# A change to a kernel

A Trainium2 kernel in raw Bass. Each change is traced through the code before it is run; then its result is given, and at the end why.

## The inputs

The reference program's inputs, by name, type and shape:

~~~text
x: float32 [3125, 128]
src: int32 [100000]
dst: int32 [100000]
edge_attr_64: float32 [100000, 64]
edge_type_16: int32 [100000]
L0_gnn_We1: float32 [320, 32]
L0_gnn_be1: float32 [32]
L0_gnn_We2: float32 [32, 128]
L0_gnn_be2: float32 [128]
L0_gnn_Wn1: float32 [256, 64]
L0_gnn_bn1: float32 [64]
L0_gnn_Wn2: float32 [64, 128]
L0_gnn_bn2: float32 [128]
L1_gnn_W: float32 [128, 128]
L1_gnn_a_src: float32 [4, 32]
L1_gnn_a_tgt: float32 [4, 32]
L2_gnn_W: float32 [128, 128]
L2_gnn_a_left: float32 [16, 8]
L2_gnn_a_right: float32 [16, 8]
L2_gnn_bias: float32 [128]
L3_gnn_bases: float32 [8, 128, 128]
L3_gnn_coefficients: float32 [16, 8]
L3_gnn_w_self: float32 [128, 128]
~~~

## The kernel

This version passes the check below. Parts that the changes do not touch are left out, as marked.

~~~python
import math
from contextlib import ExitStack
from itertools import chain
import concourse.bass as bass
from concourse import mybir
ALU = mybir.AluOpType
ACT = mybir.ActivationFunctionType
AX = mybir.AxisListType
F32 = mybir.dt.float32
I32 = mybir.dt.int32
BF16 = mybir.dt.bfloat16
SP, DVE, ACTE, PEE = mybir.EngineType.SP, mybir.EngineType.DVE, mybir.EngineType.Activation, mybir.EngineType.PE
F16 = mybir.dt.float16
P = 128
N_NODES = 3125
N_BINS = -(-N_NODES // P)
N_ROWS = N_BINS * P
FULL = N_NODES // P
LAST = N_NODES - FULL * P
D = 128
# ... lines 21 to 23 left out
TILES = 4
BLOCK = TILES * P
HALF_TILES = TILES // 2
HALF = HALF_TILES * P
UNROLL = 16
GROUP = 8
WIDE = 2 * GROUP
N_FULL = -(-N_EDGES // HALF)
N_MAIN = -(-N_EDGES // BLOCK)
N_EXTRA = N_BINS - 1
N_BLOCKS = N_MAIN + N_EXTRA // 2
N_HALVES = 2 * N_BLOCKS
# ... lines 36 to 39 left out
N_REL, N_BASES = 16, 8
HID1, HID2 = 32, 64
IN_D = EDGE_D + HID1
# ... lines 43 to 45 left out
WORDS = 1024
N_TILES = N_BLOCKS * TILES
KEY_BIT, INDEX_BIT = 18, 2
LAST_WORD = 0x7F000000
SRC_AT = 12
CHUNK = 5
LEVELS = P.bit_length() - 1
MIXED = IN_TURN = list(range(N_BLOCKS))
def real_halves(o):
    return [h for h in range(2) if o >= N_MAIN or 2 * o + h < N_FULL]
def real_tiles(o):
    return [t for t in range(TILES) if t // HALF_TILES in real_halves(o) and (o < N_MAIN or t % HALF_TILES == 0)]
def half_width(o):
    return P if o >= N_MAIN else HALF
def tile_slice(o):
    tiles = real_tiles(o)
    return slice(0, tiles[-1] + 1, HALF_TILES if o >= N_MAIN else 1)
# ... lines 63 to 85 left out
        self.eng, self.sem, self.n = eng, sem, 0
    def do(self, ins):
        self.n += 1
        ins.then_inc(self.sem, 1)
        self.eng.wait_ge(self.sem, self.n)
# ... lines 91 to 104 left out
    def sem(self, name):
        self.taken.append(self.nc.alloc_semaphore(name=f"{self.tag}_s_{name}"))
        return self.taken[-1]
# ... lines 108 to 207 left out
        ins = v.tensor_single_scalar(p_i[:, bit:bit + 1], p_i[:, 0:1], bit, ALU.logical_shift_right)
# ... lines 209 to 261 left out
def relation_weights(v, g, s_in, s_wall):
    v.wait_ge(s_in, 32)
    per_base = g.coef[:].rearrange("p (r b) -> p r b", b=N_BASES)
    wide, n = [D, 4, D], 0
    for r in range(0, N_REL, 4):
        wall = g.wall[:, r:r + 4, :]
        for b in range(N_BASES):
            ge(v, s_wall, n)
            v.tensor_tensor(g.part[:] if b else wall, g.bases[:, b, :].unsqueeze(1).broadcast_to(wide),
                            per_base[:, r:r + 4, b:b + 1].broadcast_to(wide), ALU.mult).then_inc(s_wall, 1)
            n += 1
            yield
            if b:
                v.wait_ge(s_wall, n)
                v.tensor_tensor(wall, wall, g.part[:], ALU.add).then_inc(s_wall, 1)
                n += 1
                yield
# ... lines 279 to 281 left out
        half = size // 2
# ... lines 283 to 286 left out
        here, there = there, here
# ... lines 288 to 308 left out
    here, there = g.words_in[:].bitcast(F32), g.words[:].bitcast(F32)
# ... lines 310 to 323 left out
def merged_rows(v, g, s_mrg, s_swap):
    here, there = g.words[:].bitcast(F32), g.words_in[:].bitcast(F32)
    scratch = g.H[:].rearrange("p a f -> p (a f)")
    other, turned = scratch[:, 0:WORDS], scratch[:, WORDS:2 * WORDS]
    n = swaps = 0
    for level in range(1, LEVELS + 1):
        for bit in range(level - 1, -1, -1):
            if bit == level - 1:
                own, far = g.sign[:, level:level + 1], g.less_sign[:, level:level + 1]
            else:
                own = far = g.turn_sign[:, bit:bit + 1]
            yield
            yield
            swaps += len(partners(2 ** bit))
            v.wait_ge(s_swap, 16 * swaps)
            v.tensor_scalar(turned, other, far, None, ALU.mult).then_inc(s_mrg, 1)
            n += 1
            v.wait_ge(s_mrg, n)
            v.scalar_tensor_tensor(there, here, own, turned, ALU.mult, ALU.min).then_inc(s_mrg, 1)
            n += 1
            here, there = there, here
        yield
        v.wait_ge(s_mrg, n)
        v.tensor_scalar(there, here, g.sign[:, 0:1], None, ALU.mult).then_inc(s_mrg, 1)
        n += 1
        here, there = there, here
        step = WORDS // 2
        while step:
            yield
            for _ in exchange(v, s_mrg, n, here, there, WORDS, step, False):
                pass
            n += 1
            here, there, step = there, here, step // 2
def swap_rows(sp, g, s_mrg, s_out, s_swap):
    here, there = g.words, g.words_in
# ... lines 359 to 375 left out
SORT_K = N_MAIN // 2
# ... lines 377 to 387 left out
        ins = v.scalar_tensor_tensor(sort.pick[:, a % PICKS, :], sort.rank[:], sort.base[0:SORT_P, a:a + 1],
                                     sort.in_bin[0], ALU.add, ALU.mult)
# ... lines 390 to 392 left out
    for n, half in enumerate(HALVES):
# ... lines 394 to 397 left out
        for n, half in enumerate(HALVES):
# ... lines 399 to 414 left out
def opening(nc, g, args, edges_dram, rec_d_dram):
    with Core(nc, "ord") as c:
        sort = Shared()
# ... lines 418 to 420 left out
        sort.bin_i = c.sb("bin_i", [SORT_P, SORT_J], I32)
        sort.bin_f, hot = c.sb("bin_f", [SORT_P, SORT_J], BF16), c.sb("hot", [SORT_P, SORT_J])
        sort.in_bin = [c.sb(f"in_bin{n}", [SORT_P, SORT_J], BF16)[:] for n in range(4)]
        sort.rank = c.sb("rank", [SORT_P, SORT_J], F16)
        pos_i = c.sb("pos_i", [SORT_P, SORT_J], I32)
        spare = c.sb("spare", [SORT_K, 12 * BLOCK + 1], I32)[:]
# ... lines 427 to 429 left out
        sort.pick = c.sb("pick", [SORT_P, PICKS, SORT_J])
        sort.counts = c.sb("counts", [SORT_P, N_BINS + 1])
        sort.blocks_i = c.sb("blocks_i", [P, N_BINS], I32)
        sort.upto, sort.base, sort.step = (c.sb(n, [P, N_BINS]) for n in ("upto", "base", "step"))
        sort.past, sort.cols = c.sb("past", [N_BINS, EXTRA]), c.sb("cols", [N_BINS, 1])
        sort.blocks, sort.odd, sort.start_f = g.ends, g.odd, c.sb("start_f", [P, N_EXTRA])
        bins_f = c.sb("bins_f", [P, N_HALVES])
# ... lines 437 to 439 left out
        ht, stage = c.sb("ht", [D, N_ROWS]), c.sb("stage", [P, N_BINS, HID1])
        eps = c.sb("eps", [P, 1])
        sort.p_pos, sort.p_total, sort.p_tab = (c.ps(n) for n in ("pos", "total", "tab"))
        sort.p_place = [sort.p_pos, sort.p_tab]
        p_t, p_m = [c.ps(f"t{n}") for n in range(2)], [c.ps(f"m{n}") for n in range(3)]
        sort.p_before = p_t[0]
# ... lines 446 to 451 left out
        turn, s_x = c.sems("turn", 4), c.sems("x", N_BINS // CHUNK)
# ... lines 453 to 542 left out
        def _(v):
# ... lines 544 to 567 left out
            def keep_nodes(n):
                bins = groups[n]
                here, wide = slice(bins[0], bins[-1] + 1), [P, len(bins), IN_D]
# ... lines 571 to 651 left out
        def _(gp):
# ... lines 653 to 663 left out
            with gp.If(unsorted > 0):
# ... lines 665 to 669 left out
                gp.iota(slot_no, pattern=[[1, BLOCK]], base=0, channel_multiplier=0).then_inc(s_slot, 1)
# ... lines 671 to 677 left out
def source_tables(v, ch, g, sort, turn, bins_f, s_cnt):
    v.wait_ge(s_cnt, 1)
    yield from block_tables(v, ch, g, sort, turn, g.bin_s, bins_f, g.start_s)
    yield ch.do(v.tensor_scalar(g.shift_s[:], bins_f[:], float(-P), 1.0 - P, ALU.mult, ALU.add))
THREE = [range(a, min(a + 3, N_BINS)) for a in range(0, N_BINS, 3)]
def span(bins):
    return slice(bins[0], bins[-1] + 1)
class Norm:
    def __init__(self, nc, c, g, layer):
        self.g, self.layer = g, layer
        self.stats, self.mv = c.sb("stats", [P, N_BINS, 6]), c.sb("mv", [P, N_BINS, 2])
        self.eps = c.sb("eps", [P, 1])
        self.s_own, self.s_fin, self.s_var, self.s_std, self.s_rstd, self.s_h = (
            c.sem(n) for n in "own fin var std rstd h".split())
    def begin(self, v):
        g = self.g
        self.ch = Chain(v, self.s_own)
        v.memset(self.eps[:], EPS)
        if self.layer > 1:
# ... lines 697 to 699 left out
            sums = g.acc[:, :, 0:self.heads * (self.f + 1)].rearrange("p a (h f) -> p a h f", h=self.heads)
            self.sums, total = sums, sums[:, :, :, self.f]
            self.ch.do(v.scalar_tensor_tensor(self.den, total, 0.0, total, ALU.is_equal, ALU.add))
            self.ch.do(v.reciprocal(self.den, self.den))
    def residual(self, v, n):
        g, ch, here = self.g, self.ch, span(THREE[n])
        if self.layer == 1:
            for a in THREE[n]:
                ins = v.scalar_tensor_tensor(g.X[:, a, :], g.bn2[:], g.acc[:, a, D:D + 1], g.X[:, a, :],
                                             ALU.mult, ALU.add)
# ... lines 710 to 718 stand in the diff
                                      self.den[:, a, :].unsqueeze(2).broadcast_to([P, self.heads, self.f]), ALU.mult)
            ch.do(ins)
            ch.do(v.tensor_tensor(g.X[:, here, :], g.X[:, here, :], g.TMP[:, here, :], ALU.add))
        v.sem_inc(self.s_fin, 1)
    def scan(self, v, n):
        for a in THREE[n]:
            ins = v.bn_stats(self.stats[:, a, :], self.g.X[:, a, :])
        self.ch.do(ins)
        for a in THREE[n]:
            ins = v.bn_aggr(self.mv[:, a, :], self.stats[:, a, :])
        ins.then_inc(self.s_var, 1)
    def deviation(self, act, n):
        act.wait_ge(self.s_var, n + 1)
        here = span(THREE[n])
        act.activation(self.g.std[:, here], self.mv[:, here, 1], ACT.Sqrt, bias=self.eps[:]).then_inc(self.s_std, 1)
    def scales(self, v, n):
        here = span(THREE[n])
        v.wait_ge(self.s_std, n + 1)
        self.ch.do(v.reciprocal(self.g.var[:, here], self.g.std[:, here]))
        v.scalar_tensor_tensor(self.g.mu[:, here], self.mv[:, here, 0], -1.0, self.g.var[:, here],
                               ALU.mult, ALU.mult).then_inc(self.s_rstd, 1)
    def apply(self, act, n):
        g = self.g
        act.wait_ge(self.s_rstd, n + 1)
        for a in THREE[n]:
            ins = act.activation(g.H[:, a, :], g.X[:, a, :], ACT.Relu, bias=g.mu[:, a:a + 1], scale=g.var[:, a:a + 1])
        ins.then_inc(self.s_h, 1)
    def clear(self, gp):
        for n, bins in enumerate(THREE):
            gp.wait_ge(self.s_fin, n + 1)
            gp.memset(self.g.acc[:, span(bins), :], 0.0)
def turn_three(pe, g, norm, p_t, n, s_tc, s_t):
    pe.wait_ge(norm.s_h, n + 1)
# ... lines 752 to 754 left out
    mm.then_inc(s_t, 1)
def keep_three(act, ht, p_t, n, s_t, s_tc):
    bins = THREE[n]
    act.wait_ge(s_t, n + 1)
    act.copy(ht[:, bins[0] * P:(bins[-1] + 1) * P], p_t[n % len(p_t)][:, 0:len(bins) * P]).then_inc(s_tc, 1)
def attention_nodes(nc, g, layer, tables):
    heads = 4 if layer == 1 else 8
    f, wide = D // heads, D + 2 * heads
    with Core(nc, f"n{layer}") as c:
        norm = Norm(nc, c, g, layer)
        ht, w = c.sb("ht", [D, N_ROWS]), c.sb("w", [D, wide])
        prod = c.sb("prod", [D, 2, heads, f])
        whole = c.sb("stage", [P, N_BINS, tables.shape[-1]])
        stage = whole[:, :, 0:heads * (f + 1)].rearrange("p a (h f) -> p a h f", h=heads)
        p_t, p_m, p_w = [c.ps(f"t{i}") for i in range(2)], [c.ps(f"m{i}") for i in range(2)], c.ps("w")
        s_t, s_tc, s_w, s_wc, s_m, s_mc, s_row, s_one, s_prod = (
# ... lines 771 to 773 left out
        def _(v):
# ... lines 775 to 778 left out
            rows = g.a1 if layer == 1 else g.a2
# ... lines 780 to 834 left out
        def _(sp):
            if layer == 1:
                sp.wait_ge(s_one, 1)
            rows = tables.rearrange("(a n) f -> n a f", a=N_BINS)
# ... lines 839 to 845 left out
def ge(eng, sem, value):
    if isinstance(value, int) and value <= 0:
        return
    eng.wait_ge(sem, value)
AT_ONCE = 4
def halves_of(nc, engine, table, order, most):
# ... lines 852 to 856 left out
    def two(k):
# ... lines 858 to 860 left out
        at = o % AT_ONCE * 2
# ... lines 862 to 874 left out
def gather_stage(gp, offsets, row, table, s_free, s_g, order, ready=None):
# ... lines 876 to 883 left out
def source_of(g, word=0):
# ... lines 885 to 887 left out
    own, more, at = c.sb("own", [P, N_BINS]), c.sb("more", [P, N_EXTRA]), c.sb("at", [P, N_EXTRA])
# ... lines 889 to 897 left out
def edge_mlp(nc, g, args, edge_attr, edges_dram, rec_d_dram):
    with Core(nc, "mlp") as c:
        hot = [c.sb(f"hot{b}", [P, TILES, P]) for b in range(RING)]
# ... lines 901 to 919 left out
        s_loc, s_hot_t, s_q, s_neg, s_ord, s_res, s_src = (
            c.sem(n) for n in "loc hot_t q neg ord res src".split())
# ... lines 922 to 1031 left out
        def _(pe):
# ... lines 1033 to 1041 left out
            def sides(k):
                wide = half_width(MIXED[k])
                return [(n, slice(n * HALF, n * HALF + wide), p_h2[n * HID2:(n + 1) * HID2, 0:wide]) for n in range(2)]
            def firsts(k):
                wide = half_width(MIXED[k])
# ... lines 1047 to 1082 left out
            def mm_nm(k, q, b):
# ... lines 1084 to 1086 left out
                for t in range(2):
                    for n in range(2):
                        if n * HALF_TILES + t not in real_tiles(MIXED[k]):
                            continue
                        rows = slice(n * HID2, (n + 1) * HID2)
# ... lines 1092 to 1105 left out
        def _(v):
# ... lines 1107 to 1125 left out
            def make_hot(k, q, b):
                v.wait_ge(s_loc, k + 1)
                ge(v, s_sum, k - (RING - 1))
                tick(v, s_tick)
                for t in real_tiles(MIXED[k]):
                    ins = v.tensor_scalar(hot[b % RING][:, t, :], g.iota[:],
                                          g.rec_d[:, MIXED[k] * TILES + t, 1:2].bitcast(F32), None, ALU.is_equal)
                ins.then_inc(s_hot, 1)
# ... lines 1134 to 1151 left out
RING = 4
# ... lines 1153 to 1161 left out
def bring_aims(sp, dst, starts, aim, o, s_aim):
    if o >= N_MAIN:
        for h, start in starts(o):
            sp.dma_start(aim[:, h * HALF:h * HALF + P], dst[bass.ds(start, P)].partition_broadcast(P)).then_inc(s_aim, 16)
    else:
        n = min(BLOCK, N_EDGES - o * BLOCK)
        sp.dma_start(aim[:, 0:n], dst[o * BLOCK:o * BLOCK + n].partition_broadcast(P)).then_inc(s_aim, 32)
def add_sum(nc, v, g, bin_of, p_sum, width, ring, s_sum, s_acc, s_tick):
    bins = halves_of(nc, DVE, bin_of, MIXED, N_BINS - 1)
    def fn(k, q, b):
# ... lines 1172 to 1174 left out
        v.wait_ge(s_sum, k + 1)
        for h, a in both:
            ge(v, s_acc, 2 * k + h)
            there = g.acc[:, bass.ds(a, 1), 0:width]
            v.tensor_tensor(there, there, half_sum(bank, h, width).unsqueeze(1), ALU.add).then_inc(s_acc, 3 - len(both) if h == 0 else 1)
    return fn
WORD_RUNS = [(n, min(n + 32, EXTRA)) for n in range(0, EXTRA, 32)]
DECODED_FIRST, DECODE_EVERY = 3, 12
def word_run(g, n):
# ... lines 1184 to 1192 stand in the diff
    at = {SUMMED_AT + CHUNKS * e: e for e in range(EARLY)}
    rest = iter(range(EARLY, N_BLOCKS))
# ... lines 1195 to 1217 stand in the diff
        ht = g.rec_d[:].rearrange("p a w -> p (a w)").bitcast(F32)[:, 0:N_ROWS]
        ring, banks = 3, 4
        stage = c.sb("stage", [P, ring, N_REL * D])
        sort = Shared()
        sort.blocks_i = c.sb("blocks_i", [P, N_BINS], I32)
        sort.blocks, sort.upto, sort.step = (c.sb(n, [P, N_BINS]) for n in ("blocks", "upto", "step"))
        sort.past, sort.cols = c.sb("past", [N_BINS, EXTRA]), c.sb("cols", [N_BINS, 1])
        sort.odd, sort.start_f = c.sb("odd", [P, N_EXTRA]), c.sb("start_f", [P, N_EXTRA])
        bins_f = c.sb("bins_f", [P, N_HALVES])
        hot = [c.sb(f"hot{b}", [P, TILES, P]) for b in range(HOTS)]
# ... lines 1228 to 1242 stand in the diff
        bank = [p_acc[:, n * 512:(n + 1) * 512] for n in range(len(fours))]
        p_m, p_t, sort.p_total, sort.p_pos = bank[0:banks], bank[4:5], bank[5], bank[6]
        s_v, s_t, s_tc, s_w, s_wc, s_m, s_mc, s_ma, s_cnt, s_in, s_row, s_node_i, s_early, s_tabs = (
# ... lines 1246 to 1253 stand in the diff
        def decoded(o):
# ... lines 1255 to 1275 stand in the diff
                if bins[0] < last:
                    sp.dma_start(out[bins[0] * P:last * P, :].rearrange("(a b) f -> b a f", b=P),
                                 g.X[:, bins[0]:last, :]).then_inc(s_o, 16)
            sp.dma_start(out[FULL * P:N_NODES, :], g.X[0:LAST, FULL, :]).then_inc(s_o, 16)
            sp.wait_ge(s_o, 16 * len(fours))
            sp.wait_ge(s_row, 48)
        @block.gpsimd
        def _(gp):
# ... lines 1284 to 1289 stand in the diff
                                          bass.IndirectOffsetOnAxis(node_i[:, at:at + 1], axis=0)).then_inc(s_early, 16)
            for n in range(ring):
                gp.wait_ge(s_out[n], 16 * len(range(n, N_BINS, ring)))
            for r, o in enumerate(REST):
                if r >= UNROLL:
                    gp.wait_ge(s_sum, ORDER.index(REST[r - UNROLL]) + 1)
                gp.wait_ge(s_ix, decoded(o))
                for t in real_tiles(o):
                    at = o * TILES + t
                    gp.indirect_dma_start(row[r % UNROLL][:, t, :], None, tables,
                                          bass.IndirectOffsetOnAxis(g.index[:, at:at + 1], axis=0)
# ... lines 1301 to 1310 stand in the diff
                for part in range(4):
# ... lines 1312 to 1321 stand in the diff
            starts = starts_of(nc, ACTE, g.start_s)
            for o in range(N_MAIN, N_BLOCKS):
                for h, start in starts(o):
# ... lines 1325 to 1335 stand in the diff
            pe.matmul(sort.p_total[:, 0:N_BINS], g.ones[0:SORT_P, :], g.counts[:], start=True, stop=True).then_inc(s_cnt, 1)
            turn_three(pe, g, norm, p_t, 0, s_tc, s_t)
            pe.wait_ge(s_wc, 1)
            def product(a, part):
                if a:
                    vector = by_vector(a - 1, part)
                    pe.wait_ge(s_mc if vector else s_ma, copies(vector, a - 1, part))
# ... lines 1343 to 1345 left out
            for a in range(N_BINS):
                pe.wait_ge(s_tc, a // 3 + 1)
                for part in range(4):
                    product(a, part)
                if a % 3 == 1 and a // 3 + 1 < len(THREE):
                    turn_three(pe, g, norm, p_t, a // 3 + 1, s_tc, s_t)
                if a == TURNS_AT:
                    table_turns(pe, g, sort, turn)
                if a == SUMS_AT:
                    table_sums(pe, g, sort, turn)
# ... lines 1356 to 1362 stand in the diff
            rest_bins, early_bins = (halves_of(nc, PEE, g.bin_s, ORDER, N_BINS - 1) for _ in range(2))
            def mm_sum(k):
                o = ORDER[k]
                both = (early_bins if o < EARLY else rest_bins)(k)
                pe.wait_ge(s_hot, k + 1)
                if o < EARLY:
                    pe.wait_ge(s_part, (CHUNKS - 1) * (o + 1))
                    here = early[o]
                else:
                    r = o - EARLY
                    pe.wait_ge(s_g[r % UNROLL], landed(REST, r))
# ... lines 1374 to 1379 left out
                mm.then_inc(s_sum, 1)
            def chunk(n):
                e, i = divmod(n, CHUNKS)
                if i == 0:
                    pe.wait_ge(s_early, 16 * TILES * (e + 1))
                    ge(pe, s_part, (CHUNKS - 1) * e)
                    for t in range(TILES):
                        mm = pe.transpose(p_x[:, t * P:(t + 1) * P], early[e][:, t, :], g.ident[:])
                else:
                    t, side = divmod(i - 1, 2)
                    pe.wait_ge(s_turned, e + 1)
                    ge(pe, s_part, (CHUNKS - 1) * e + i - 1)
                    mm = pe.matmul(p_x[:], turned[:, e % 2, t * P:(t + 1) * P],
                                   bases[:, 4 * side:4 * side + 4, :].rearrange("i b o -> i (b o)"), start=True, stop=True)
# ... lines 1394 to 1399 stand in the diff
        def _(v):
            ch = Chain(v, s_v)
# ... lines 1402 to 1428 stand in the diff
                        v.wait_ge(s_m, banks * a + part + 1)
                        if first and a >= ring:
# ... lines 1431 to 1441 stand in the diff
                    v.wait_ge(s_word[-1], 16 * N_EXTRA)
                    halves, tiles = slice(EXTRA, N_HALVES), slice(HALF_TILES * EXTRA, HALF_TILES * N_HALVES, HALF_TILES)
                    each = 1
                else:
                    v.wait_ge(s_word[n], 16)
                    halves, each = slice(*WORD_RUNS[n]), HALF_TILES
                    tiles = slice(HALF_TILES * halves.start, HALF_TILES * halves.stop)
                v.tensor_scalar(g.index[:, tiles], g.word[:, tiles], INDEX_BIT, 0xFFFF, ALU.logical_shift_right,
                                ALU.bitwise_and).then_inc(s_ix, 1)
                v.tensor_single_scalar(number[:, tiles], g.word[:, tiles], KEY_BIT, ALU.logical_shift_right).then_inc(s_node, 1)
                v.wait_ge(s_node, i + 1)
                wide = [P, halves.stop - halves.start, each]
# ... lines 1454 to 1475 stand in the diff
                    share, part = g.mixes[:, e * TILES + t, b:b + 1], p_x[:, j * D:(j + 1) * D]
                    if b == 0:
                        ins = v.tensor_scalar(there, part, share, None, ALU.mult)
                    else:
                        ins = v.scalar_tensor_tensor(there, part, share, there, ALU.mult, ALU.add)
                    if j < 3:
                        mixed.do(ins)
                ins.then_inc(s_part, 1)
# ... lines 1484 to 1494 stand in the diff
            for bins in fours:
                here = span(bins)
                v.tensor_tensor(g.X[:, here, :], g.X[:, here, :], p_acc[:, bins[0] * D:(bins[-1] + 1) * D].rearrange(
                    "p (a f) -> p a f", f=D), ALU.add).then_inc(s_sums, 1)
def three_parts(v, ch, parts, rest, x):
    ch.do(v.tensor_copy(parts[:, :, 0, :], x))
    ch.do(v.tensor_tensor(rest, x, parts[:, :, 0, :], ALU.subtract))
# ... lines 1502 to 1504 left out
def softmax_sum(nc, g, args):
    H, f = 4, D // 4
    W = H * (f + 1)
    ROW = W + H
    LANES = GROUP * H
    cells = [P, GROUP, TILES, H]
    with Core(nc, "gat") as c:
        rows = c.sb("row", [P, WIDE, TILES, ROW])
        aim = [c.sb(f"aim{b}", [P, BLOCK], I32) for b in range(RING)]
        hot_t = [c.sb(f"hot_t{b}", [P, BLOCK], BF16) for b in range(RING)]
        hot = [c.sb(f"hot{b}", [P, TILES, P]) for b in range(4)]
        gap = [c.sb(f"gap{b}", [P, TILES, P]) for b in range(2)]
        tgt = [c.sb(f"tgt{b}", [P, 2, 3 * H], BF16) for b in range(WIDE)]
        parts, rest = c.sb("parts", [P, N_BINS, 3, H], BF16), c.sb("rest", [P, N_BINS, H])
        s_split, s_term, s_twice, s_begun, s_least, s_old = (c.sem(n) for n in "split term twice begun least old".split())
        raw, low, score, less = (c.sb(n, [P, 2, TILES, GROUP, H]) for n in "raw low score less".split())
        local = c.sb("local", [P, 2, TILES, GROUP, H])
# ... lines 1522 to 1524 left out
        sums = c.sb("sums", [P, 2, 2 * GROUP, ROW])
        most = g.H[:].rearrange("p a f -> p (a f)")[:, 0:(N_HALVES + 1) * H].rearrange("p (n h) -> p n h", h=H)
# ... lines 1527 to 1529 left out
        p_t, p_wgt, p_fade = c.ps("t"), c.ps("wgt"), c.ps("fade")
# ... lines 1531 to 1535 left out
        s_g, s_aim, s_tick = c.sems("g", WIDE), c.sems("aim", RING), c.sem("tick")
# ... lines 1537 to 1574 left out
        def _(act):
# ... lines 1576 to 1604 left out
            def measure_gap(k, q, b):
                ge(act, s_hot, k - 1)
                tick(act, s_tick)
                for t in real_tiles(k):
                    ins = act.activation(gap[b % 2][:, t, :], g.iota[:], ACT.Square, scale=-1.0,
                                         bias=g.rec_d[:, bass.ds(k * TILES + t, 1), 1].bitcast(F32))
                ins.then_inc(s_gap, 1)
            def make_hot(k, q, b):
                act.wait_ge(s_gap, k + 1)
                ge(act, s_sum, k - 3)
                act.activation(hot[b % 4][:], gap[b % 2][:], ACT.Relu, scale=-1.0, bias=1.0).then_inc(s_hot, 1)
            def keep_sum(k, q, b):
                act.wait_ge(s_sum, k + 1)
                ge(act, s_acc, 2 * (k - (WIDE - 1)))
                at = b % GROUP * 2
                act.copy(sums[:, side(b), at:at + 2, :], p_sum[b % 2][:].rearrange("p (h w) -> p h w", h=2)[:, :, 0:ROW]).then_inc(s_kept, 1)
            def begin_extra(k, n, b, q):
                if k - (GROUP - 1) <= N_MAIN <= k:
                    act.wait_ge(s_most, known(n) + 1)
                    for at in range(0, N_EXTRA, 2 * AT_ONCE):
# ... lines 1625 to 1627 left out
                        for j, end in enumerate(ends, at):
                            ins = act.activation(begun[:, j:j + 1, :], most[:, bass.ds(end, 1), :], ACT.Relu,
                                                 scale=fresh[:, j:j + 1])
# ... lines 1631 to 1638 left out
        def _(pe):
# ... lines 1640 to 1661 left out
            def back(k, n, b, q):
                ge(pe, s_wgt, n)
                pe.wait_ge(s_top, n + 1)
                for side_at, lane_from in enumerate((lane_top, lane_mark)):
                    for t in range(TILES):
                        at = (side_at * TILES + t) * LANES
# ... lines 1668 to 1681 left out
        def _(v):
# ... lines 1683 to 1717 left out
            def tops(k, n, b, q):
                v.wait_ge(s_laned, n + 1)
                ge(v, s_back, n)
                joined, node, far = (x.rearrange("l (h e) -> l h e", h=2) for x in (same[:, 0:BLOCK], lane_loc, p_loc[0:LANES, :]))
# ... lines 1722 to 1736 left out
            def message(k, q, b):
                v.wait_ge(s_wgt, 2 * q + side(b) + 1)
                part = rows[:, b, :, 0:W].rearrange("p t (h f) -> p t h f", h=H)
# ... lines 1740 to 1746 left out
            def fades(k, n, b, q):
# ... lines 1748 to 1768 left out
                v.tensor_tensor(old, most[:, here, :], keep.unsqueeze(2).broadcast_to([P, 2 * GROUP, H]), ALU.mult).then_inc(s_old, 1)
# ... lines 1770 to 1777 left out
            def scale(k, n, b, q):
# ... lines 1779 to 1781 left out
                part = sums[:, side(b), :, 0:W].rearrange("p i (h f) -> p i h f", h=H)
                v.tensor_tensor(part, part, fade[:, side(b), 1].unsqueeze(3).broadcast_to([P, 2 * GROUP, H, f + 1]),
                                ALU.mult).then_inc(s_scaled, 1)
            bins = halves_of(nc, DVE, g.bin_d, IN_TURN, N_BINS - 1)
            def add(k, q, b):
# ... lines 1787 to 1790 left out
                for h, a in both:
# ... lines 1792 to 1794 left out
                    there = g.acc[:, bass.ds(a, 1), 0:W]
                    split = there.rearrange("p a (h f) -> p (a h) f", h=H)
                    v.tensor_tensor(kept.rearrange("p (h f) -> p h f", h=H), split,
                                    fade[:, side(b), 0, i].unsqueeze(2).broadcast_to([P, H, f + 1]),
                                    ALU.mult).then_inc(s_mul, last)
                    v.wait_ge(s_mul, n + 1)
                    v.tensor_tensor(there, kept.unsqueeze(1), sums[:, side(b), i, 0:W].unsqueeze(1), ALU.add).then_inc(s_acc, last)
# ... lines 1802 to 1807 stand in the diff
    with Core(nc, "att") as c:
        hot = [c.sb(f"hot{b}", [P, TILES, P]) for b in range(UNROLL)]
        row = [c.sb(f"row{b}", [P, TILES, heads, f + 1]) for b in range(UNROLL)]
        hot_t = [c.sb(f"hot_t{b}", [P, BLOCK]) for b in range(2)]
        tgt = [c.sb(f"tgt{b}", [P, 2, T]) for b in range(UNROLL)]
        val = [c.sb(f"val{b}", [P, TILES, heads]) for b in range(UNROLL)]
        p_hot = [c.ps(f"hot{b}") for b in range(2)]
        p_t = [c.ps(f"t{b}") for b in range(2)]
        p_sum = [c.ps(f"sum{b}") for b in range(2)]
        p_iota, p_wgt = c.ps("iota"), c.ps("wgt")
        iota, wgt = p_iota[:, 0:P], p_wgt[:, 0:TILES * heads].rearrange("p (t h) -> p t h", t=TILES)
        s_g, s_tick = c.sems("g", UNROLL), c.sem("tick")
        (s_hot, s_turn, s_turned, s_tgt, s_t, s_read, s_val, s_wgt, s_msg, s_sum, s_acc) = (
            c.sem(n) for n in "hot turn turned tgt t read val wgt msg sum acc".split())
        s_mrg, s_out, s_swap, s_iota, s_in, s_wall = (c.sem(n) for n in "mrg out swap iota in wall".split())
        g.bases, g.coef = c.sb("bases", [D, N_BASES, D]), c.sb("coef", [P, N_REL * N_BASES])
        g.part = c.sb("part", [D, 4, D])
# ... lines 1825 to 1827 left out
        def _(sp):
            sp.dma_start(g.bases[:], args["bases"].rearrange("b i o -> i b o")).then_inc(s_in, 16)
            sp.dma_start(g.coef[:], args["coefficients"].rearrange("r b -> (r b)").partition_broadcast(P)
                         ).then_inc(s_in, 16)
# ... lines 1832 to 1836 left out
        def _(act):
# ... lines 1838 to 1844 left out
            def turned(k, q, b):
                act.wait_ge(s_turn, k + 1)
                ge(act, s_t, k - 1)
                act.copy(hot_t[b % 2][:], p_hot[b % 2][:]).then_inc(s_turned, 1)
# ... lines 1849 to 1855 left out
        def _(pe):
            def turn(k, q, b):
# ... lines 1858 to 1862 left out
            def take(k, q, b):
                ge(pe, s_read, k - 1)
                pe.wait_ge(s_turned, k + 1)
# ... lines 1866 to 1869 left out
                mm.then_inc(s_t, 1)
            def mm_sum(k, q, b):
# ... lines 1872 to 1877 left out
                mm.then_inc(s_sum, 1)
            pipeline(pe, [(3, take), (1, turn), (5, mm_sum)])
        @block.vector
        def _(v):
            v.tensor_copy(iota, g.iota[:]).then_inc(s_iota, 1)
            v.wait_ge(s_iota, 1)
            def make_hot(k, q, b):
                ge(v, s_sum, k - (UNROLL - 1))
                v.tensor_tensor(hot[b][:], iota.unsqueeze(1).broadcast_to([P, TILES, P]), rec_f(g.rec_d, MIXED[k]),
                                ALU.is_equal).then_inc(s_hot, 1)
            def score(k, q, b):
                v.wait_ge(s_g[b], landed(MIXED, k))
                v.wait_ge(s_t, k + 1)
# ... lines 1891 to 1893 left out
                there = p_t[b % 2][:, 0:TILES * T].rearrange("p (t w) -> p t w", t=TILES)[:, here]
                v.tensor_tensor(x, row[b][:, here, :, f], there, ALU.add).then_inc(s_read, 1)
                v.wait_ge(s_read, k + 1)
                v.scalar_tensor_tensor(x, x, 0.2, x, ALU.mult, ALU.max).then_inc(s_val, 1)
            def message(k, q, b):
                v.wait_ge(s_wgt, k + 1)
                here = tile_slice(MIXED[k])
                v.tensor_copy(row[b][:, here, :, f], wgt[:, here])
                for t in real_tiles(MIXED[k]):
                    ins = v.tensor_tensor(row[b][:, t, :, 0:f], row[b][:, t, :, 0:f],
                                          wgt[:, t, :].unsqueeze(2).broadcast_to([P, heads, f]), ALU.mult)
# ... lines 1905 to 1911 stand in the diff
        def sb(name, shape, dt=F32):
            return ctx.enter_context(nc.sbuf_tensor(name, shape, dt))
        def dram(name, shape, dt=F32):
            return nc.dram_tensor(name, shape, dt).ap()
        g.ident, g.ones, g.earlier = sb("ident", [P, P]), sb("ones", [P, P]), sb("earlier", [P, P])
        g.iota, g.iota_blocks = sb("iota", [P, P]), sb("iota_blocks", [P, N_HALVES])
        g.rec_d = sb("rec_d", [P, HALF_TILES * N_HALVES, DW], I32)
        g.bin_d, g.bin_s = sb("bin_d", [1, N_HALVES], I32), sb("bin_s", [1, N_HALVES], I32)
        rec_d_dram = dram("rec_d_dram", [N_POS, DW], I32)
        g.words_dram = dram("words_dram", [P * WORDS], I32)
        g.words = sb("words", [P, WORDS], I32)
        g.words_in = sb("words_in", [P, WORDS], I32)
        g.word, g.index = g.words[:, 0:HALF_TILES * N_HALVES], g.words_in[:, 0:HALF_TILES * N_HALVES]
        g.sign, g.less_sign, g.turn_sign = sb("sign", [P, LEVELS + 1]), sb("less_sign", [P, LEVELS + 1]), sb("turn_sign", [P, LEVELS])
        g.start_s, g.shift_s = sb("start_s", [1, N_EXTRA], I32), sb("shift_s", [P, N_HALVES])
        g.iota_p, g.node, g.keep = sb("iota_p", [P, 1]), sb("node", [P, N_HALVES]), sb("keep", [P, N_HALVES])
# ... lines 1928 to 1933 left out
        g.X = sb("X", [P, N_BINS, D])
# ... lines 1935 to 1939 left out
        g.a1, g.a2, g.bias2 = sb("a1", [P, 2, D]), sb("a2", [P, 2, D]), sb("bias2", [P, D])
        constants(nc, g)
        g.p_i, g.counts = sb("p_i", [P, LEVELS], I32), sb("counts_s", [SORT_P, N_BINS])
        g.H, g.TMP = sb("H", [P, N_BINS, D]), sb("TMP", [P, N_BINS, D])
        g.mu, g.var, g.std = (sb(n, [P, N_BINS]) for n in ("mu", "var", "std"))
        g.acc = sb("acc", [P, N_BINS, 136])
# ... lines 1946 to 1970 left out
    arrays, args = {}, {}
# ... lines 1972 to 1974 left out
        args[short] = nc.dram_tensor(f"in_{name}", a.shape, _mybir.dt.from_np(a.dtype), kind="ExternalInput").ap()
# ... lines 1976 to 1979 left out
~~~

## The check

Each version is built for the chip and then run in the instruction-level simulator with its race detector on. The run must end, and the outputs must be finite and agree with the reference within bounds. A version can fail by a data race, a semaphore race, a deadlock, NaN or inf, wrong values, a read of memory that it has not written, or a refusal by the build. The simulator fills memory that was never written with NaN and refuses most reads of bytes that still belong to an earlier tile. The race detector takes semaphore waits and drains, with what follows from them, as order. Queue order serves between TensorE's matmuls and transposes, except in the row-tile case below; on another engine it does not order a compute instruction's write after an earlier compute instruction's read, whatever the distance. It also counts as data races, when nothing orders them, two engines on one PSUM bank and 32-partition quadrant, reads included; two matmuls from different row tiles of one tiling mode into one bank and quadrant; and two Pool instructions in which different Q7 cores both read or both write the same 16 partitions, the cores being counted from each operand's start partition. A wait on an engine's compute instruction covers its earlier compute instructions. Most reads of SBUF or PSUM bytes last written under another tensor's name are refused, padding included.

## Change 1, to the kernel above

~~~diff
--- before.py
+++ after.py
@@ -710,9 +710,6 @@
             ch.do(ins)
             ch.do(v.tensor_tensor(g.X[:, here, :], g.X[:, here, :], g.acc[:, here, 0:D], ALU.add))
         else:
-            if self.layer == 3:
-                v.tensor_tensor(g.X[:, here, :], g.X[:, here, :],
-                                g.bias2[:].unsqueeze(1).broadcast_to([P, len(THREE[n]), D]), ALU.add)
             for a in THREE[n]:
                 ins = v.tensor_tensor(g.TMP[:, a, :].rearrange("p (h f) -> p h f", h=self.heads),
                                       self.sums[:, a, :, 0:self.f],
@@ -1184,9 +1181,10 @@
     first, last = WORD_RUNS[n]
     return (g.word[:, HALF_TILES * first:HALF_TILES * last].rearrange("p (k t) -> p k t", t=HALF_TILES),
             g.words_dram[first * HALF:last * HALF].rearrange("(k p t) -> p k t", p=P, t=HALF_TILES))
-EARLY = 12
+EARLY = 16
 CHUNKS = 9
 CHUNKS_AT, TAKEN_AT, SUMMED_AT = 2, 6, 16
+FOR_NORM = 4
 TURNS_AT, SUMS_AT = 12, 15
 HOTS = 8
 def source_order():
@@ -1195,23 +1193,25 @@
     return [at[k] if k in at else next(rest) for k in range(N_BLOCKS)]
 ORDER, REST = source_order(), list(range(EARLY, N_BLOCKS))
 def by_vector(a, part):
-    return part == 3 or part == 1 and a >= len(THREE) - 2
+    return a >= FOR_NORM and part % 2 == 1
 def copies(vector, a, part):
     return sum(by_vector(*divmod(n, 4)) == vector for n in range(4 * a + part + 1))
-def early_coefs(v, ch, g, spare, kind_i, kind, coef, s_in):
-    wide = [P, EARLY * TILES, N_REL]
-    one, prod = (spare[:, n].rearrange("p (t r) -> p t r", r=N_REL) for n in range(2))
-    word = g.word[:, 0:EARLY * TILES]
-    yield ch.do(v.tensor_scalar(kind_i[:], word, INDEX_BIT, N_REL - 1, ALU.logical_shift_right, ALU.bitwise_and))
-    yield ch.do(v.tensor_copy(kind[:], kind_i[:]))
-    yield ch.do(v.tensor_single_scalar(kind[:], kind[:], 1.0, ALU.add))
-    yield ch.do(v.tensor_tensor(one, g.iota[:, 0:N_REL].unsqueeze(1).broadcast_to(wide),
-                                kind[:].unsqueeze(2).broadcast_to(wide), ALU.is_equal))
+def early_coefs(v, ch, g, one, prod, kind_i, kind, coef, s_in):
+    word, most = g.word[:, 0:EARLY * TILES], EARLY * TILES // 2
+    wide = [P, most, N_REL]
+    one, prod = (x.rearrange("p (t r) -> p t r", r=N_REL) for x in (one, prod))
+    per_base = coef[:].rearrange("p (r b) -> p b r", b=N_BASES)
+    ch.do(v.tensor_scalar(kind_i[:], word, INDEX_BIT, N_REL - 1, ALU.logical_shift_right, ALU.bitwise_and))
+    ch.do(v.tensor_copy(kind[:], kind_i[:]))
+    ch.do(v.tensor_single_scalar(kind[:], kind[:], 1.0, ALU.add))
     v.wait_ge(s_in, 32)
-    per_base = coef[:].rearrange("p (r b) -> p b r", b=N_BASES)
-    for b in range(N_BASES):
-        yield ch.do(v.tensor_tensor(prod, one, per_base[:, b].unsqueeze(1).broadcast_to(wide), ALU.mult))
-        yield ch.do(v.tensor_reduce(g.mixes[:, :, b], prod, AX.X, ALU.add))
+    for n in range(2):
+        here = slice(n * most, (n + 1) * most)
+        ch.do(v.tensor_tensor(one, g.iota[:, 0:N_REL].unsqueeze(1).broadcast_to(wide),
+                              kind[:, here].unsqueeze(2).broadcast_to(wide), ALU.is_equal))
+        for b in range(N_BASES):
+            ch.do(v.tensor_tensor(prod, one, per_base[:, b].unsqueeze(1).broadcast_to(wide), ALU.mult))
+            ch.do(v.tensor_reduce(g.mixes[:, here, b], prod, AX.X, ALU.add))
 def relation(nc, g, args, tables, out):
     with Core(nc, "rel") as c:
         norm = Norm(nc, c, g, 3)
@@ -1228,15 +1228,14 @@
         number, local = c.sb("number", [P, HALF_TILES * N_HALVES], I32), c.sb("local", [P, HALF_TILES * N_HALVES])
         rows = c.sb("row", [P, UNROLL, TILES, D])
         row = [rows[:, b] for b in range(UNROLL)]
-        spare = rows[:, 0:4].rearrange("p (n b) t f -> p n (b t f)", n=2)[:, :, 0:EARLY * TILES * N_REL]
         bases, coef = c.sb("bases", [D, N_BASES, D]), c.sb("coef", [P, N_REL * N_BASES])
         turned = c.sb("turned", [D, 2, BLOCK])
         kind_i, kind = c.sb("kind_i", [P, EARLY * TILES], I32), c.sb("kind", [P, EARLY * TILES])
         node_i = c.sb("node_i", [P, EARLY * TILES], I32)
         g.mixes = c.sb("mixes", [P, EARLY * TILES, N_BASES])
-        homes = [g.TMP[:].rearrange("p a f -> p (a f)"), g.acc[:].rearrange("p a f -> p (a f)")]
-        half = EARLY // 2
-        early = [homes[o // half][:, o % half * BLOCK:(o % half + 1) * BLOCK].rearrange("p (t f) -> p t f", t=TILES)
+        homes = [home[:].rearrange("p a f -> p (a f)") for home in (g.TMP, g.acc, g.H)]
+        each = N_ROWS // BLOCK
+        early = [homes[o // each][:, o % each * BLOCK:(o % each + 1) * BLOCK].rearrange("p (t f) -> p t f", t=TILES)
                  for o in range(EARLY)]
         fours = [range(a, min(a + 4, N_BINS)) for a in range(0, N_BINS, 4)]
         p_acc, p_x = c.ps("acc", (P, len(fours) * 4 * D)), c.ps("x")
@@ -1246,8 +1245,8 @@
             c.sem(n) for n in "v t tc w wc m mc ma cnt in row node_i early tabs".split())
         s_out, turn = c.sems("out", ring), c.sems("turn", 4)
         s_g, s_word = c.sems("g", UNROLL), c.sems("word", len(WORD_RUNS) + 1)
-        s_ix, s_hot, s_sum, s_node, s_loc, s_sums, s_o, s_chunk, s_turned, s_part, s_mix = (
-            c.sem(n) for n in "ix hot sum node loc sums o chunk turned part mix".split())
+        s_ix, s_gap, s_hot, s_sum, s_node, s_loc, s_sums, s_o, s_chunk, s_turned, s_part, s_mix = (
+            c.sem(n) for n in "ix gap hot sum node loc sums o chunk turned part mix".split())
         block = c.block()
         runs = list(range(len(WORD_RUNS)))
         order = runs[:5] + [len(runs)] + runs[5:]
@@ -1255,21 +1254,26 @@
             return order.index(len(runs) if o >= N_MAIN else 2 * o // 32) + 1
         @block.sync
         def _(sp):
-            for n in runs:
+            def words(n):
                 sp.dma_start(*word_run(g, n)).then_inc(s_word[n], 16)
-            sp.dma_start(bases[:], args["bases"].rearrange("b i o -> i b o")).then_inc(s_in, 16)
-            sp.dma_start(coef[:], args["coefficients"].rearrange("r b -> (r b)").partition_broadcast(P)).then_inc(s_in, 16)
+            words(0)
             by_node = g.tabh.rearrange("(a n) f -> n a f", a=N_BINS)
             by_bin = tables.rearrange("(a n r) f -> a n (r f)", a=N_BINS, n=P)
             for a in range(N_BINS):
-                if a in (2, 5, 7):
-                    n = (2, 5, 7).index(a)
+                if a in (1, 2, 4):
+                    n = (1, 2, 4).index(a)
                     here = slice(THREE[3 * n][0], THREE[3 * n + 2][-1] + 1)
                     sp.wait_ge(norm.s_h, 3 * n + 3)
                     sp.dma_start(by_node[:, here, :], g.H[:, here, :]).then_inc(s_row, 16)
-                sp.wait_ge(s_mc, copies(True, a, 3))
+                ge(sp, s_mc, copies(True, a, 3))
                 sp.wait_ge(s_ma, copies(False, a, 3))
                 sp.dma_start(by_bin[a], stage[:, a % ring, :]).then_inc(s_out[a % ring], 16)
+                if a in (20, 22):
+                    words((20, 22).index(a) + 1)
+            sp.dma_start(coef[:], args["coefficients"].rearrange("r b -> (r b)").partition_broadcast(P)).then_inc(s_in, 16)
+            sp.dma_start(bases[:], args["bases"].rearrange("b i o -> i b o")).then_inc(s_in, 16)
+            for n in runs[3:]:
+                words(n)
             for n, bins in enumerate(fours):
                 last = min(bins[-1] + 1, FULL)
                 sp.wait_ge(s_sums, n + 1)
@@ -1284,6 +1288,8 @@
             gp.wait_ge(s_node_i, 1)
             gp.wait_ge(s_row, 48)
             for o in range(EARLY):
+                if o == 2 * each:
+                    gp.wait_ge(s_t, len(THREE))
                 for t in range(TILES):
                     at = o * TILES + t
                     gp.indirect_dma_start(early[o][:, t, :], None, g.tabh,
@@ -1301,10 +1307,15 @@
                                           ).then_inc(s_g[r % UNROLL], 16)
         @block.scalar
         def _(act):
-            norm.deviation(act, 0)
-            norm.apply(act, 0)
-            keep_three(act, ht, p_t, 0, s_t, s_tc)
-            norm.deviation(act, 1)
+            def scaled(n):
+                if n < len(THREE):
+                    norm.deviation(act, n)
+                if 0 < n <= len(THREE):
+                    norm.apply(act, n - 1)
+            for n in range(3):
+                scaled(n)
+                if n == 1:
+                    keep_three(act, ht, p_t, 0, s_t, s_tc)
             for a in range(N_BINS):
                 if a >= ring:
                     act.wait_ge(s_out[a % ring], 16 * (a // ring))
@@ -1312,10 +1323,8 @@
                     if not by_vector(a, part):
                         act.wait_ge(s_m, banks * a + part + 1)
                         act.copy(stage[:, a % ring, part * 512:(part + 1) * 512], p_m[part]).then_inc(s_ma, 1)
-                if a + 2 < len(THREE):
-                    norm.deviation(act, a + 2)
-                if a + 1 < len(THREE):
-                    norm.apply(act, a + 1)
+                scaled(2 * a + 3)
+                scaled(2 * a + 4)
                 if a % 3 == 1 and a // 3 + 1 < len(THREE):
                     keep_three(act, ht, p_t, a // 3 + 1, s_t, s_tc)
             act.wait_ge(s_tabs, 1)
@@ -1325,11 +1334,23 @@
                     at = (2 * o + h) * HALF_TILES
                     act.dma_start(g.word[:, at:at + 1], g.words_dram[bass.ds(start, P)].rearrange("(p t) -> p t", t=1)
                                   ).then_inc(s_word[-1], 16)
-            for e in range(EARLY):
-                act.wait_ge(s_chunk, CHUNKS * e + 1)
-                if e >= 2:
-                    act.wait_ge(s_part, (CHUNKS - 1) * (e - 1))
-                act.copy(turned[:, e % 2, :], p_x[:]).then_inc(s_turned, 1)
+            def measure_gap(k):
+                o = ORDER[k]
+                ge(act, s_sum, k - (HOTS - 1))
+                act.wait_ge(s_loc, decoded(o))
+                for t in real_tiles(o):
+                    at = o * TILES + t
+                    ins = act.activation(hot[k % HOTS][:, t, :], g.iota[:], ACT.Square, scale=-1.0, bias=local[:, at:at + 1])
+                ins.then_inc(s_gap, 1)
+            def make_hot(k):
+                act.wait_ge(s_gap, k + 1)
+                there = hot[k % HOTS][:, tile_slice(ORDER[k]), :]
+                act.activation(there, there, ACT.Relu, scale=-1.0, bias=1.0).then_inc(s_hot, 1)
+            for k in range(N_BLOCKS + 1):
+                if k < N_BLOCKS:
+                    measure_gap(k)
+                if k:
+                    make_hot(k - 1)
         @block.tensor
         def _(pe):
             pe.transpose(p_m[3][:, 0:D], g.w_self[:], g.ident[:]).then_inc(s_w, 1)
@@ -1356,7 +1377,6 @@
             pe.wait_ge(s_mc, copies(True, N_BINS - 1, 3))
             pe.wait_ge(s_ma, copies(False, N_BINS - 1, 3))
             pe.wait_ge(s_tabs, 1)
-            pe.wait_ge(s_in, 32)
             for a in range(N_BINS):
                 pe.matmul(p_acc[:, a * D:(a + 1) * D], ht[:, a * P:(a + 1) * P], g.w_self[:],
                           start=(a % 4 == 0), stop=True, skip_group_check=True)
@@ -1394,6 +1414,9 @@
                 mm.then_inc(s_chunk, 1)
             for k in range(N_BLOCKS):
                 mm_sum(k)
+                if k == CHUNKS_AT:
+                    pe.wait_ge(s_in, 32)
+                    pe.wait_ge(s_mix, 1)
                 if 0 <= k - CHUNKS_AT < CHUNKS * EARLY:
                     chunk(k - CHUNKS_AT)
         @block.vector
@@ -1402,27 +1425,17 @@
             v.wait_ge(s_w, 1)
             v.tensor_copy(g.w_self[:], p_m[3][:, 0:D]).then_inc(s_wc, 1)
             norm.begin(v)
-            norm.residual(v, 0)
-            norm.scan(v, 0)
-            norm.residual(v, 1)
-            norm.scales(v, 0)
-            norm.scan(v, 1)
+            for n in range(len(THREE)):
+                norm.residual(v, n)
+                if n:
+                    norm.scales(v, n - 1)
+                norm.scan(v, n)
+            norm.scales(v, len(THREE) - 1)
             v.wait_ge(s_word[0], 16)
             v.tensor_scalar(node_i[:], g.word[:, 0:EARLY * TILES], INDEX_BIT + 4, 0xFFF, ALU.logical_shift_right,
                             ALU.bitwise_and).then_inc(s_node_i, 1)
-            def tables_s():
-                yield from source_tables(v, ch, g, sort, turn, bins_f, s_cnt)
-                v.sem_inc(s_tabs, 1)
-                yield from early_coefs(v, ch, g, spare, kind_i, kind, coef, s_in)
-            later = tables_s()
+            later = source_tables(v, ch, g, sort, turn, bins_f, s_cnt)
             for a in range(N_BINS):
-                n = a + 2
-                if n < len(THREE):
-                    norm.residual(v, n)
-                if n <= len(THREE):
-                    norm.scales(v, n - 1)
-                if n < len(THREE):
-                    norm.scan(v, n)
                 first = True
                 for part in range(4):
                     if by_vector(a, part):
@@ -1431,11 +1444,10 @@
                             v.wait_ge(s_out[a % ring], 16 * (a // ring))
                         first = False
                         v.tensor_copy(stage[:, a % ring, part * 512:(part + 1) * 512], p_m[part]).then_inc(s_mc, 1)
-                        if n > len(THREE):
-                            next(later, None)
+                        next(later, None)
             for _ in later:
                 pass
-            v.sem_inc(s_mix, 1)
+            v.sem_inc(s_tabs, 1)
             def decode(i):
                 n = order[i]
                 if n == len(runs):
@@ -1454,22 +1466,15 @@
                 v.tensor_tensor(local[:, tiles].rearrange("p (h t) -> p h t", t=each),
                                 number[:, tiles].rearrange("p (h t) -> p h t", t=each),
                                 g.shift_s[:, halves].unsqueeze(2).broadcast_to(wide), ALU.add).then_inc(s_loc, 1)
-            def make_hot(k):
-                o = ORDER[k]
-                ge(v, s_sum, k - (HOTS - 1))
-                v.wait_ge(s_loc, decoded(o))
-                here, wide = tile_slice(o), [P, len(real_tiles(o)), P]
-                v.tensor_tensor(hot[k % HOTS][:, here, :], g.iota[:].unsqueeze(1).broadcast_to(wide),
-                                local[:, o * TILES:(o + 1) * TILES][:, here].unsqueeze(2).broadcast_to(wide),
-                                ALU.is_equal).then_inc(s_hot, 1)
             mixed = Chain(v, s_mix)
             mixed.n = 1
             def mix(n):
                 e, i = divmod(n, CHUNKS)
+                v.wait_ge(s_chunk, n + 1)
                 if i == 0:
+                    v.tensor_copy(turned[:, e % 2, :], p_x[:]).then_inc(s_turned, 1)
                     return
                 t, side = divmod(i - 1, 2)
-                v.wait_ge(s_chunk, n + 1)
                 there = early[e][:, t, :]
                 for j in range(4):
                     b = 4 * side + j
@@ -1484,11 +1489,12 @@
                 v.wait_ge(s_part, (CHUNKS - 1) * e + i)
             for i in range(DECODED_FIRST):
                 decode(i)
+            early_coefs(v, ch, g, p_x[:], turned[:, 0, :], kind_i, kind, coef, s_in)
+            v.sem_inc(s_mix, 1)
             for k in range(N_BLOCKS):
                 i = DECODED_FIRST + k // DECODE_EVERY
                 if k % DECODE_EVERY == 0 and i < len(order):
                     decode(i)
-                make_hot(k)
                 if 0 <= k - TAKEN_AT < CHUNKS * EARLY:
                     mix(k - TAKEN_AT)
             v.wait_ge(s_sum, N_BLOCKS)
@@ -1802,6 +1808,10 @@
             pipeline(v, [(0, make_hot_t), (3, at_end(add_terms)), (4, at_end(elu)), (6, at_end(tops)),
                          (8, at_end(subtract)), (16, message), (19, at_end(fades)),
                          (20, at_end(scale)), (28, add)])
+def add_bias(v, g):
+    for bins in THREE:
+        here = g.X[:, span(bins), :]
+        yield v.tensor_tensor(here, here, g.bias2[:].unsqueeze(1).broadcast_to([P, len(bins), D]), ALU.add)
 def attention_sum(nc, g, args):
     heads, f = 8, D // 8
     W, T = heads * (f + 1), heads
@@ -1905,7 +1915,7 @@
                 ins.then_inc(s_msg, 1)
             unrolled([(0, make_hot), (3, score), (4, message),
                       (6, add_sum(nc, v, g, g.bin_d, p_sum, W, 2, s_sum, s_acc, s_tick))],
-                     chain(merged_rows(v, g, s_mrg, s_swap), relation_weights(v, g, s_in, s_wall)), UNROLL)
+                     chain(add_bias(v, g), merged_rows(v, g, s_mrg, s_swap), relation_weights(v, g, s_in, s_wall)), UNROLL)
 def graph_layers(nc, args, out):
     g = Shared()
     with ExitStack() as ctx:
~~~

### Trace

1. The diff, in order.
   - `Norm.residual` loses the layer-3 `bias2` add; `add_bias` puts it on X inside `attention_sum`.
   - `EARLY` 12 to 16; `FOR_NORM = 4`; `by_vector` becomes parts 1 and 3 for a >= 4.
   - `early_coefs` stops being a generator; scratch becomes `p_x` and `turned[:, 0]`.
   - `homes` gains g.H; `spare` goes; `s_gap` is added.
   - SP: words, coef and bases are issued later; the by_node steps move to a in (1, 2, 4).
   - Pool: waits `s_t` before early block 12.
   - Act: norm steps are rearranged; `measure_gap` and `make_hot` replace the `turned` copies.
   - PE: the `s_in` wait moves to k == 2, joined by `s_mix`.
   - DVE: all norm work precedes the a loop; `next(later, None)` becomes unconditional after each vector copy; `s_tabs` is incremented after the loop; DVE does the `turned` copy.

2. Bias. X is updated in nine disjoint slices during `attention_sum`, and relation later adds TMP to it. The sum is the same up to rounding. The load of `g.bias2` and the body of `unrolled` are left out, so nothing further is drawn from them.

3. Early homes. `each = 3200 // 512 = 6`, so blocks 0-5 are in TMP, 6-11 in acc (3400 columns) and 12-15 in H columns 0-2047. Who still reads H? The three by_node DMAs do, closed by `gp.wait_ge(s_row, 48)`. The nine `turn_three` calls do as well, closed by `gp.wait_ge(s_t, len(THREE))`, where each call ends in `mm.then_inc(s_t, 1)`. TMP and acc are last read by residuals that precede the `s_node_i` increment on DVE.

4. `early_coefs`. `most = 32`, and 32 x 16 = 512 columns is exactly one fp32 bank of `p_x` and exactly `turned[:, 0, :]`. The product has one PSUM input, which the Trainium skill's PSUM page allows. Does PE write `p_x` meanwhile? Its first chunk is at k == 2, after `pe.wait_ge(s_mix, 1)`, which follows the chain's waits. PE blocks 0-2 are ORDER 16, 17, 18 and need decode 2, done before `early_coefs`. No cycle arises there.

5. `turned` on DVE. `mix(9e)` waits `s_chunk >= 9e+1`, which covers PE's matmuls on block e-2, then copies and increments `s_turned`; chunk i = 1 waits `s_turned >= e+1`. The transposes of e wait `s_part >= 8e`. For e = 0, mix(8) is at k = 14 and the sum at k = 16. For e = 15, mix(143) is at k = 149 and the sum at k = 151. N_EDGES is left out; the 131072-word sort suggests enough blocks. Closed as far as printed.

6. Hot on Act. Square of (local - iota), then Relu(1 - x), gives the 0/1 mask. `s_gap` orders the two, and `ge(act, s_sum, k - 7)` protects the slot. Decodes: k = 17 needs o = 32, run 2, decoded among the first three; k = 35 needs o = 48, decode(3), done at k = 0. Closed.

7. Act's norm order. Before the loop: deviations 0-2 and applies 0, 1. At a = 0: apply 2 and apply 3; at a = 1: applies 4 and 5; at a = 3: apply 8 through `scaled(9)`. SP waits `s_h` 3, 6, 9 at a = 1, 2, 4. Act at a = 3 needs only the store of a = 0, which SP issues first. Closed.

8. Copies. Rows 0-3 are all on Act, so `copies(True, a, 3)` is 0 there and SP uses `ge`. From a = 4 DVE takes parts 1 and 3. `product(a, part)` waits for the copy of row a-1 in the same part. The w_self transpose in `p_m[3]` is protected by `s_wc`. The counts agree, but PE row a now needs DVE's copies of row a-1 at parts 1 and 3.

9. The generator. What does DVE do between those copies? Old: `if n > len(THREE): next(later, None)`, n = a + 2, len(THREE) = 9, so the first step came at a = 8, two per row. Steps 1-2 at a = 8, 9-10 at a = 12, 15-16 at a = 15. New: steps 1-2 at a = 4, 11-12 at a = 9, 15-16 at a = 11, 17-18 at a = 12, 23-24 at a = 15. PE's places are unchanged: `TURNS_AT, SUMS_AT = 12, 15`, and `table_turns` is issued only after all products of row 12.

10. Does a generator step wait on PE? The body of `block_tables` is left out. What is printed: it receives `turn`, four semaphores shared with `table_turns` and `table_sums`; `sort.cols` and `sort.past` have bins on partitions, while the counts lie along the free axis. Only PE results in PSUM can turn them; Act's printed lines never touch them, and the Trainium skill's PSUM page says neither DMA nor GpSimd can read PSUM. So DVE must wait for `table_turns` in some step W, build `past`, and hand it to `table_sums` in some step S >= W.

11. Bound on S from the passing version. PE stood in `table_sums` after row 15's products; DVE could run steps up to 16 and was then held at (16, 1) by `v.wait_ge(s_m, banks * a + part + 1)`. Since that version ended, S <= 16. Likewise the input of `table_turns` was ready by step 10. Hence W <= 16, and probably about 11.

12. The new version with W = 11. Step 11 follows copy (9, 1). DVE waits for `table_turns`. PE runs row 10 up to `product(10, 3)`, which waits `s_mc >= copies(True, 9, 3)` = 12. DVE has made 11 copies and cannot make the twelfth. PE never reaches a == 12. Both wait for ever. The same holds for every W up to 15: step 15 follows copy (11, 1), and `product(12, 3)` needs (11, 3).

13. Escape tested: W = S = 16 follows copy (11, 3), and PE could then finish row 12. The wait for `table_sums` would next have to fall at step 22 or later (after copy (14, 3)), with at least five steps between that need nothing from PE. That needs a generator padded just so, which nothing printed suggests. Starting steps earlier does not help, because PE's side is fixed by row.

14. Weighing. The races looked for at H, `p_x`, `turned` and hot close. The remaining fault is the table handshake: DVE takes its table steps four rows earlier while `TURNS_AT` stays 12, so DVE waits for a turn that PE issues only after copies DVE has still to make. It follows from program order on both queues, whatever the timing. The forecast is a deadlock in relation's row loop; the residual doubt is the unprinted step count in `block_tables`.

Verdict before the run: it deadlocks (chance of passing: 12 in 100).

### Result

The version deadlocked.

~~~text
DeadlockException: Deadlock detected!
simulate(): machine quiescent with 13 timeline(s) still parked — deadlock:
  Core 0: DVE waits for PE, PE waits for DVE.
  The program has branches, so an instruction said to be still to come may never run.
  Core 0: DVE is stuck at I-95690 (TensorCopy, kernel.py:179): rel_s_turn1 (Sem124) is 0 and must be >= 1. PE I-90239 (Matmult, kernel.py:192) would add 1, but comes 20 instructions after I-90205, where PE is stuck.
  Core 0: PE is stuck at I-90205 (Matmult, kernel.py:1364): rel_s_mc (Sem112) is 9 and must be >= 10. DVE I-95693 (TensorCopy, kernel.py:1446) would add 1, but comes 2 instructions after I-95690, where DVE is stuck; 32 more instructions would add to it.
  Core 0: SP is stuck at I-85249 (EventSemaphore, just before kernel.py:1270): rel_s_mc (Sem112) is 9 and must be >= 10. DVE I-95693 (TensorCopy, kernel.py:1446) would add 1, but comes 2 instructions after I-95690, where DVE is stuck; 32 more instructions would add to it.
  Core 0: PL is stuck at I-85479 (R
~~~

## Trying a fix

Step 12 found this cycle with W = 11; the run shows W = 9. `rel_s_mc` 9 is copy (8, 1), and its missing tenth, (8, 3), holds `product(9, 3)`. PE needs both table places four rows earlier, as DVE's steps moved.

~~~diff
--- before.py
+++ after.py
@@ -1186,5 +1186,5 @@
 CHUNKS_AT, TAKEN_AT, SUMMED_AT = 2, 6, 16
 FOR_NORM = 4
-TURNS_AT, SUMS_AT = 12, 15
+TURNS_AT, SUMS_AT = FOR_NORM + 4, FOR_NORM + 7
 HOTS = 8
 def source_order():
~~~

With 8 and 11, PE reaches `table_turns` needing copies through (7, 3), the eighth; DVE waits after its ninth. Steps 14 to 16 likewise meet `table_sums` after row 11. Every step and both places shift by four rows, so the passing version's order returns. The counts close. The remaining risk is a fault in the unrun second half: the H homes, scratch in `p_x`, or masks on Act. Chance of passing: 79 in 100.

The patched version passed the check.

The simulator run confirms that the shifted places break the cycle; the patched version was not run on a chip. The patch cures the fault and keeps the earlier steps. "PE needs both table places four rows earlier" is too strong: holding `next(later, None)` back until a = 8 would restore the old order too, at the price of those earlier steps. That steps 14 to 16 meet `table_sums` is a guess, since the body of `block_tables` is left out, and no run tested the second place alone.

## Why change 1 failed

The deciding rule comes from the code: each engine runs in program order and stands at an unmet semaphore wait, so a step that waits for PE must not precede a copy that PE needs on its way to the increment. Before the change, `if n > len(THREE)` with n = a + 2 held the first step back to a = 8. The hang guide of the Trainium skill lists unsatisfiable waits as a cause of hangs, so a chip would hang too (not run).

The trace in hindsight. The forecast was right. Step 9, counting generator steps against `TURNS_AT`, decided it, and step 12 drew the cycle. Step 11 is false in "probably about 11": the waiting step is the ninth. Step 12's example of eleven copies and a need of 12 inherits that guess, though its argument for every W up to 15 covers the real case.

Step 10 is too strong in "Only PE results in PSUM can turn them": VectorE transposes 32 x 32 blocks within SBUF, and DMAs can move data across partitions. That DVE waits for PE here is shown by the message on `rel_s_turn1`.

Steps 10 to 13 rested on the left-out body of `block_tables`, bounded through the passing schedule. The result rules out the escape of step 13, which needed the wait at step 16. The other closings, on H, `p_x`, `turned` and hot, agree with the pass of the patched version in the simulator.

To carry over. When a change moves the steps of a generator interleaved with another engine's loop, or that engine's increment point, recount which row each step falls in, and check that a step waiting on that engine does not precede anything the engine needs before it reaches its increment.
